# A change to a kernel

A Trainium2 kernel in raw Bass. Each change is traced through the code before it is run; then its result is given, and at the end why.

## The inputs

The reference program's inputs, by name, type and shape:

~~~text
x: float32 [3125, 128]
src: int32 [100000]
dst: int32 [100000]
edge_type_200: int32 [100000]
edge_weight1: float32 [100000, 1]
L0_gnn_V1: float32 [8, 128, 128]
L0_gnn_comp1: float32 [200, 8]
L0_gnn_loop1: float32 [128, 128]
L0_gnn_bias1: float32 [128]
L0_gnn_V2: float32 [8, 128, 128]
L0_gnn_comp2: float32 [200, 8]
L0_gnn_loop2: float32 [128, 128]
L0_gnn_bias2: float32 [128]
L1_gnn_W1: float32 [128, 128]
L1_gnn_b1: float32 [128]
L1_gnn_W2: float32 [128, 128]
L1_gnn_b2: float32 [128]
~~~

## The kernel

This version passes the check below. Parts that the changes do not touch are left out, as marked.

~~~python
from contextlib import ExitStack
import concourse.bass as bass
import numpy as np
from concourse import mybir
ALU = mybir.AluOpType
ACT = mybir.ActivationFunctionType
AX = mybir.AxisListType
F32, F16, BF16, I32, U8 = mybir.dt.float32, mybir.dt.float16, mybir.dt.bfloat16, mybir.dt.int32, mybir.dt.uint8
P = 128
N, D, E, R, NB = 3125, 128, 100000, 200, 8
GROUPS = -(-N // P)
LAST_ROWS = N - (GROUPS - 1) * P
TILES = 784
# ... lines 14 to 24 left out
UNIT_AT.update({at: QUADS + 5 + i for i, at in enumerate(((22, 1), (22, 2), (22, 3), (23, 0), (23, 1), (23, 2), (23, 3), (24, 0), (24, 1)))})
# ... lines 26 to 31 left out
SLOTS_RING = 8
RING = SLOTS_RING * CHUNK
CHUNKS = TILES // CHUNK
CPG = 4
# ... lines 36 to 40 left out
MARGIN = CN + 2
# ... lines 42 to 51 left out
PICKED = 22 * CPG
# ... lines 53 to 56 left out
ET = 8
ET_CHUNKS = TILES // ET
# ... lines 59 to 70 left out
class Chain:
    def __init__(self, eng, sem, base=0):
        self.eng, self.sem, self.at, self.count = eng, sem, base, 0
    def link(self, ins):
        self.at, self.count = self.at + 1, self.count + 1
        ins.then_inc(self.sem, 1)
        self.eng.wait_ge(self.sem, self.at)
# ... lines 78 to 371 left out
class Coefficients:
    def __init__(self, nc, io, t, ctx, name):
# ... lines 374 to 380 left out
        self.onehot_ready, self.product_done, self.coef_ready = sem("onehot_ready"), sem("product_done"), sem("coef_ready")
# ... lines 382 to 387 left out
    def make_onehot(self, eng, m, quarter_m, s):
        after(eng, self.product_done, m - 1)
# ... lines 390 to 394 left out
    def multiply(self, eng, m, s):
# ... lines 396 to 401 left out
        ins.then_inc(self.product_done, 1)
    def scale(self, eng, m, slot=None):
        eng.wait_ge(self.product_done, m + 1)
# ... lines 405 to 438 left out
    def hold(self, act, sem, value):
        if isinstance(value, int) and value <= 0:
            return
        act.wait_ge(sem, value)
        act.sem_inc(self.sem_passed, 1)
# ... lines 444 to 498 left out
        out = t.S[0][:, bass.ds(g, 1), :, :].rearrange("p a b c -> p (a b) c")
        s.activation(out, self.parts[:, :, :], ACT.Copy).then_inc(self.parts_kept, 1)
        if rows_dram is not None:
            self.hold(act, self.parts_kept, 2 * (g + 1))
            act.dma_start(rows_dram[bass.ds(g * P, P), :], one(t.HP[0], g)).then_inc(self.rows_out, 16)
    def dve_x(self, dve, g):
        t, v = self.t, self.nc.vector
        self.k = Chain(dve, self.chain, 8 * g)
        after(dve, self.xs_kept, g)
        dve.wait_ge(self.out_done, g + 1)
        v.tensor_tensor(self.xs[:, :], self.bank(g)[:, 0:P], one(t.X, g), ALU.add).then_inc(self.xs_ready, 1)
        dve.wait_ge(self.xs_ready, g + 1)
        self.k.link(v.bn_stats(self.stats[:, :], self.xs[:, :]))
        dve.sem_inc(self.sem_passed, 1)
        self.k.link(v.bn_aggr(self.mv[:, :], self.stats[:, :]))
        v.tensor_scalar(self.roots[:, 0:1], self.mv[:, 1:2], EPS, None, ALU.add)
        v.tensor_scalar(self.roots[:, 1:2], t.deg[:, bass.ds(g, 1)], 1.0, None, ALU.add).then_inc(self.var_ready, 1)
    def dve_norm(self, dve, g):
        t, v, k = self.t, self.nc.vector, self.k
        dve.wait_ge(self.sd_ready, g + 1)
        k.link(v.reciprocal(self.roots[:, :], self.roots[:, :]))
        v.tensor_scalar(t.dinv[:, bass.ds(g, 1)], self.roots[:, 1:2], 1.0, None, ALU.mult)
        k.link(v.tensor_scalar(self.r[:, :], self.xs[:, :], self.mv[:, 0:1], self.roots[:, 0:1], ALU.subtract, ALU.mult))
        v.tensor_scalar(self.hn[:, :], self.r[:, :], 0.0, None, ALU.max).then_inc(self.hn_ready, 1)
    def dve_parts(self, dve, g):
        t, v, k = self.t, self.nc.vector, Chain(dve, self.chain, 8 * g + 4)
        after(dve, self.parts_kept, g if self.in_chunks else 2 * g)
        dve.wait_ge(self.w1_done, g + 1)
        k.link(v.tensor_scalar(self.hp[:, :], self.bank(g)[:, P:2 * P], self.roots[:, 1:2], None, ALU.mult))
        split(v, k, self.hp, self.r, self.parts, self.parts_ready)
        assert self.k.count == 4 and k.count == 4
def split(v, k, whole, r, parts, done):
    k.link(v.tensor_scalar(parts[:, 0, :], whole[:, :], 1.0, None, ALU.mult))
    k.link(v.tensor_tensor(r[:, :], whole[:, :], parts[:, 0, :], ALU.subtract))
    k.link(v.tensor_scalar(parts[:, 1, :], r[:, :], 1.0, None, ALU.mult))
    v.tensor_tensor(parts[:, 2, :], r[:, :], parts[:, 1, :], ALU.subtract).then_inc(done, 1)
def relational_layer(nc, io, t, layer, rows_in, rows_out):
    name = f"rel{layer}"
    with ExitStack() as ctx:
        sb = lambda n, s, d: ctx.enter_context(nc.sbuf_tensor(f"{name}_{n}", s, d))
        sem = lambda n: semaphore(nc, t, ctx, f"{name}_{n}")
        ps = lambda n: ctx.enter_context(nc.psum_tensor(f"{name}_{n}", [P, 512], F32))
        idx = [sb(f"idx{i}", [P, n * CHUNK], I32) for i, n in enumerate((2, 2, 4))]
        C = [sb(f"C{i}", [P, CHUNK, NB, TW], F32) for i in range(2)]
        ZT = [sb(f"ZT{i}", [P, NB, ZW], F32) for i in range(2)]
        fin = Finish(nc, t, ctx, name, layer, whole=False)
        ps_z = [ps("ps_z0"), ps("ps_z1")]
        idx_ready = sem("idx_ready")
        ring_even, ring_odd = t.first_in if layer == 0 else (sem("ring_even"), sem("ring_odd"))
        consts_ready, match_ready, c_ready = sem("consts_ready"), sem("match_ready"), sem("c_ready")
        z_done, edges_done, zt_kept = sem("z_done"), sem("edges_done"), sem("zt_kept")
        passed = sem("waits_passed")
        ring = t.ring
        keys, nodes, lows = t.ps_c[:, 0:KEYS], t.ps_c[:, 0:TW], t.ps_c[:, 0:P]
        match = [t.ps_c[:, 256 + i * CHUNK * TW:256 + (i + 1) * CHUNK * TW].rearrange("p (i w) -> p i w", w=TW) for i in range(2)]
        node_ids = t.ps_c[:, 384:384 + SRC_BLOCKS]
        if layer == 0:
            M = [sb(f"M{i}", [P, CHUNK, KEYS], BF16) for i in range(2)]
            lo = [sb(f"lo{i}", [P, CHUNK, P], BF16) for i in range(2)]
            A = [sb(f"A{i}", [P, SRC_BLOCKS, ZW], F16) for i in range(2)]
            ps_a = [ps("ps_a0"), ps("ps_a1")]
            m_ready, m_free, a_done, a_kept = sem("m_ready"), sem("m_free"), sem("a_done"), sem("a_kept")
            deg_done, deg_kept, a_out = sem("deg_done"), sem("deg_kept"), sem("a_out")
            deg_sum, deg_summed = sb("deg_sum", [P, P], F32), sem("deg_summed")
            co = Coefficients(nc, io, t, ctx, name)
            sources, ps_p = 2, [ps("ps_p")]
        else:
            ps_early = t.carried[1]
            early_in, row_in = [sem(f"early_in{s}") for s in range(2)], sem("root_row_in")
            early_done, early_kept = sem("early_done"), sem("early_kept")
            root_row = sb("root_row", [P, QUAD * P], F32)
            roots, roots_t = t.norm[:, 5 * P:5 * P + GROUPS], t.norm[0:GROUPS, 0:P]
            plus_ready, root_ready, roots_turned, roots_kept, roots_out = (sem(n) for n in ("plus_ready", "root_ready", "roots_turned", "roots_kept", "roots_out"))
            sources, ps_p = SOURCES, [ps("ps_p0"), t.carried[0]]
            fin.ps_last = ps_p[PICKED % 2]
        src_row, pick = [sb(f"src_row{i}", [P, P], I32) for i in range(sources)], sb("pick", [P, SRC_BLOCKS, P], BF16)
        h_parts = sb("h_parts", [P, SRC_BLOCKS, 3, P], BF16)
        h_rest = t.dst[:, 0:SPLIT_GROUPS * P].rearrange("p (g n) -> p g n", n=P)
        src_in = [sem(f"src_row_in{i}") for i in range(sources)]
        split_chain, split_done = sem("split_chain"), sem("split_done")
# ... lines 579 to 584 stand in the diff
            eng.wait_ge(s, value)
            eng.sem_inc(passed, 1)
        def groups(eng, body):
            for g in range(4):
                body(g, g % 2)
            ends = (FIRST_EARLY, STATIC) if layer else (GROUPS - 3,)
            for begin, end in zip((4,) + ends, ends):
                loop[0] = begin
                with eng.Fori(begin // 2, end // 2) as pair:
                    for parity in range(2):
                        body(pair * 2 + parity, parity)
            for g in range(ends[-1], GROUPS):
                body(g, g % 2)
        def chunks_of(g):
            return CHUNKS - (GROUPS - 1) * CPG if is_group(g, GROUPS - 1) else CPG
        def makes(g, j):
            return layer == 0 and not (isinstance(g, int) and g * CPG + j + AHEAD >= ET_CHUNKS)
        loop = [0]
        def unit_of(g, j):
            if layer == 0:
                return None
            if isinstance(g, int):
                return UNIT_AT.get((g, j))
            return g - FIRST_EARLY if loop[0] == FIRST_EARLY and j == 2 else None
        def blocks_of(u):
            first = u // QUADS * PASS if isinstance(u, int) else 0
            return first, first + PASS
        def bank(b, n):
            return b[:, 0:n * CN].rearrange("p (a n) -> p a n", n=CN)
        def half_bank(b):
            return b[:, 0:SRC_BLOCKS * HN].rearrange("p (a n) -> p a n", n=HN)
        def first_picks(c):
            return isinstance(c, int) and FIRST_PICK <= c < END_PICK and c % 2 == 1
        def number(g, j):
            return 2 * g - 2 + j // 2
        def gathers(s, late=False):
            return CHUNK if late else CHUNK - (1 if layer == 1 else s % 2)
        def landings(half, s, late=False):
            if layer == 1 and late:
                return PICKED // 2 * (gathers(s) * 16) + (half - PICKED // 2) * (CHUNK * 16)
            if layer == 0 and s % 2 == 1:
                return half * (CHUNK * 16) if isinstance(half, int) and half < 3 else half * (gathers(s) * 16) + 2 * 16
            return half * (gathers(s) * 16)
        @block.gpsimd
        def _(pool):
            g_ = nc.gpsimd
            def stage(which, c):
# ... lines 632 to 644 stand in the diff
                    hold(pool, idx_ready, m * 3 + (s // 2 - 2))
                if not is_end and s in (0, 2, 6):
                    stage({0: 1, 2: 2, 6: 0}[s], c + 2)
                which, start = (s // 2, s % 2) if s < 4 else (2, s - 4)
                for i in range(gathers(s, late)):
                    if isinstance(c, int) and c * CHUNK + i >= GATHERED:
                        break
                    if i == HALF:
                        half_way(c)
                    n = start * CHUNK + i
                    g_.indirect_dma_start(ring[:, s * CHUNK + i, :], None, rows_in,
                                          bass.IndirectOffsetOnAxis(ap=idx[which][:, n:n + 1], axis=0)).then_inc(landed, 16)
            def ahead_of(c, h):
                if layer == 0:
                    begun = {(5, 0): 1, (5, 1): 3, (6, 0): 5, (6, 1): 6, (7, 0): 7, (7, 1): 8}
                    hold(pool, co.product_done, begun.get((c, h), 0))
                elif c == 3:
                    hold(pool, split_done, 4 + h)
                elif c >= 4 and h == 1:
                    hold(pool, picked, 2 * c - 4)
                elif c >= 4:
                    hold(pool, picked if c == 4 else edges_done, 2 if c == 4 else c - 4)
            for c in range(FIRST_TILES // CHUNK if layer == 0 else 0, SLOTS_RING):
                landed = (ring_even, ring_odd)[c % 2]
                hold(pool, landed, landings(c // 2, c))
                if c == SLOTS_RING - 2:
                    stage(0, SLOTS_RING)
                for i in range(c * CHUNK, c * CHUNK + gathers(c)):
                    if i % HALF == 0:
                        ahead_of(c, i // HALF % 2)
                    g_.indirect_dma_start(ring[:, i, :], None, rows_in, bass.IndirectOffsetOnAxis(ap=t.idx[:, i:i + 1], axis=0))\
                      .then_inc(landed, 16)
            rounds = CHUNKS // SLOTS_RING
            with pool.Fori(1, PICKED // SLOTS_RING if layer else rounds) as m:
                for s in range(SLOTS_RING):
                    chunk(m, s)
            if layer == 1:
                for s in range(SLOTS_RING):
                    chunk(PICKED // SLOTS_RING, s, late=True)
            for s in range(CHUNKS % SLOTS_RING):
                chunk(rounds, s, is_end=True, late=layer == 1)
        if layer == 0:
            @block.sync
            def _(sp):
                for m in range(AHEAD):
                    co.load(sp, m, m % 4)
                def load_sources(g, j):
                    k, s = number(g + 1, j), j // 2
                    after(sp, pick_ready, 2 * k - 2)
                    rows = io["src"].rearrange("(a n) -> a n", a=1)
                    sp.dma_start(src_row[s][:, :], rows[:, bass.ds((g * CPG + (CPG + j)) * (CHUNK * P) + (CHUNK - 1) * P, P)].to_broadcast([P, P]))\
                      .then_inc(src_in[s], 16)
                def store_slab(q, parity):
                    sp.dma_start(t.A_dram[bass.ds(q, 1), :, :].rearrange("a p (b n) -> (a p) b n", n=P),
                                 A[parity][:, :, MARGIN:MARGIN + P]).then_inc(a_out, 16)
                def group(g, parity):
                    for j in range(chunks_of(g)):
                        if makes(g, j):
                            co.load(sp, g * CPG + (j + AHEAD), (j + AHEAD) % 4)
                        if j % 2 == 1 and not (isinstance(g, int) and not first_picks((g + 1) * CPG + j)):
                            load_sources(g, j)
                        if j == 1 and not is_group(g, 0):
                            sp.wait_ge(a_kept, (g * CPG + 1) * 2)
                            store_slab(g - 1, 1 - parity)
                groups(sp, group)
                sp.wait_ge(a_kept, HALVES)
                store_slab(GROUPS - 1, (GROUPS - 1) % 2)
                sp.wait_ge(a_out, 16 * GROUPS)
        else:
            @block.sync
            def _(sp):
                def load_sources(k, s):
                    after(sp, pick_ready, 2 * (k - (SOURCES - 1)))
                    rows = io["src"].rearrange("(a n) -> a n", a=1)
                    sp.dma_start(src_row[s][:, :], rows[:, bass.ds(k * (CHUNK * P) + (CHUNK - 1) * P, P)].to_broadcast([P, P]))\
                      .then_inc(src_in[s], 16)
                def load_early(u, s):
                    b0, b1 = blocks_of(u)
                    q = u % QUADS if isinstance(u, int) else u
                    n = quad_slabs(q)
# ... lines 725 to 731 left out
                def group(g, parity):
                    for j in range(chunks_of(g)):
                        c = g * CPG + j
                        if not (isinstance(c, int) and c + (SOURCES - 1) >= PICKED):
# ... lines 736 to 754 left out
        def _(dve):
            v = nc.vector
            if layer == 0:
# ... lines 758 to 760 left out
                for m in range(AHEAD):
                    co.make_onehot(dve, m, m // 4, m % 4)
                    if m:
                        co.scale(dve, m - 1, m - 1)
# ... lines 765 to 777 left out
            def weigh(c, s, slot=0):
                after(dve, edges_done, c - 1)
                if layer == 0:
                    dve.wait_ge(co.coef_ready, c + 1)
# ... lines 782 to 795 left out
            def make_pick(c, s, turn, halves=(0, 1)):
                for h in halves:
# ... lines 798 to 800 left out
                    after(dve, picked, 2 * c + (h - 1))
# ... lines 802 to 804 left out
            def keep_picked(c, s, slot):
                dve.wait_ge(picked, 2 * c + 2)
# ... lines 807 to 836 left out
            def group(g, parity):
                is_first, is_last = is_group(g, 0), is_group(g, GROUPS - 1)
                for j in range(chunks_of(g) if layer == 0 or not is_last else 0):
                    c, s = g * CPG + j, j % 2
                    if makes(g, j):
                        co.make_onehot(dve, c + AHEAD, g + (j + AHEAD) // 4, (j + AHEAD) % 4)
                    if layer == 0:
# ... lines 844 to 849 left out
                        if j % 2 == 0:
                            behind = (g, 1) if j == 2 else (g - 1, 3)
                            if not (isinstance(g, int) and not first_picks(c - 1)):
                                keep_picked(number(*behind), 0, (parity * CPG + j - 1) % SLOTS_RING * CHUNK + CHUNK - 1)
# ... lines 854 to 863 left out
                    picks_on = layer == 1 and not (isinstance(c, int) and c + 2 >= PICKED)
                    if picks_on:
                        make_pick(c + 2, (j + 2) % SOURCES, g + (j + 2) // SOURCES, (0,))
                    if layer == 1 and not (isinstance(c, int) and c + 1 >= PICKED):
                        keep_picked(c + 1, 1 - s, (parity * CPG + j + 1) % SLOTS_RING * CHUNK + CHUNK - 1)
# ... lines 869 to 873 left out
                    if layer == 0 and not (isinstance(c, int) and c + AHEAD - 1 >= ET_CHUNKS):
                        co.scale(dve, c + (AHEAD - 1), (parity * CPG + j + AHEAD - 1) % COEF_RING)
# ... lines 876 to 903 left out
        def _(pe):
# ... lines 905 to 908 left out
            if layer == 0:
                for m in range(AHEAD):
                    co.multiply(pe, m, m % 2)
# ... lines 912 to 930 left out
            def sum_slab(c, s, at):
                keyed = lambda s, i: M[s][:, i, :].rearrange("p (a w) -> p a w", w=TW)
                half_at = (at[0:HALF], at[PE_ROW:PE_ROW + HALF])
                for h in range(2):
# ... lines 935 to 937 left out
                    if h == 0:
                        if not (isinstance(c, int) and c == 0):
                            ins = m_.matmul(into[:, :, 0:1], lo[1 - s][:, CHUNK - 1, :], keyed(1 - s, CHUNK - 1)[:, :, bass.ds(at[CHUNK + 1], 1)],
# ... lines 941 to 943 left out
                    else:
                        m_.matmul(into[:, :, 0:1], lo[s][:, HALF - 1, :], keyed(s, HALF - 1)[:, :, bass.ds(at[PE_ROW + HALF], 1)],
# ... lines 946 to 950 left out
            def sum_edges(g, c, j, at):
# ... lines 952 to 955 left out
                late = layer == 1 and isinstance(c, int) and c >= PICKED
# ... lines 957 to 976 left out
            def pick_rows(c, s):
                after(pe, row_ready, c - 1)
                for h, (b0, n) in enumerate(PICK_HALVES):
# ... lines 980 to 983 left out
                    ins.then_inc(picked, 1)
            def pick_sixth(c, k, which):
# ... lines 986 to 994 left out
                if which == 2:
                    ins.then_inc(picked, 1)
# ... lines 997 to 1004 left out
            def group(g, parity):
                is_first, is_last = is_group(g, 0), is_group(g, GROUPS - 1)
                for j in range(chunks_of(g) if layer == 0 or not is_last else 0):
# ... lines 1008 to 1017 left out
                    at = [pe.snap(r, min_val=0, max_val=limit) for r, limit in zip(regs + half_regs, limits)]
# ... lines 1019 to 1022 left out
                    if layer == 0:
                        sum_slab(c, j % 2, at)
# ... lines 1025 to 1030 left out
                    if makes(g, j):
                        co.multiply(pe, c + AHEAD, j % 2)
                    if picks_here:
                        pick_sixth(nth, j, 1)
                    if layer == 1 and not (isinstance(c, int) and c + 1 >= PICKED):
# ... lines 1036 to 1038 left out
                    s, n = sum_edges(g, c, j, at)
                    first = (parity * CPG + j) * CHUNK
                    for i in range(n):
                        if layer == 1 and i == CHUNK - 1 and not (isinstance(c, int) and c >= PICKED):
# ... lines 1043 to 1047 left out
                        ins = m_.matmul(bank(ps_z[s], NB)[:, :, bass.ds(at[i], TW)], ring[:, first + i, :], C[s][:, i, :, :],
                                        start=False, stop=(i == n - 1))
                    ins.then_inc(z_done, 1)
                    if not (isinstance(c, int) and c == CHUNKS - 1):
                        next_bank(c, s)
                        m_.matmul(bank(ps_z[1 - s], NB)[:, :, 0:1], ring[:, first + CHUNK - 1, :], C[s][:, CHUNK - 1, :, bass.ds(at[CHUNK], 1)],
                                  start=False, stop=False).then_inc(edges_done, 1)
# ... lines 1055 to 1069 left out
            if layer == 1:
                q, parity = GROUPS - 1, (GROUPS - 1) % 2
                places = [[pe.snap(r, min_val=0, max_val=MAX_AT if i < CHUNK else TW - 1) for i, r in enumerate(end)] for end in ends]
                def last_edges(j):
# ... lines 1074 to 1079 left out
                    if j == 0:
                        next_bank(c, s)
                        m_.matmul(bank(ps_z[1 - s], NB)[:, :, 0:1], ring[:, first + CHUNK - 1, :], C[s][:, CHUNK - 1, :, bass.ds(places[j][CHUNK], 1)],
                                  start=False, stop=False).then_inc(edges_done, 1)
# ... lines 1084 to 1109 left out
        def _(act):
# ... lines 1111 to 1113 left out
            def places(g, j, parity, at):
                copies = [(parity, at[0])]
                if j == 0 and not is_group(g, 0):
                    copies.append((1 - parity, at[1]))
                if j == CPG - 1 and not is_group(g, GROUPS - 1):
                    copies.append((1 - parity, at[1]))
                return copies
            def spread_slab(g, j, parity, at, h):
# ... lines 1122 to 1126 left out
                for into, column in places(g, j, parity, at):
                    ins = s_.activation(A[into][:, :, bass.ds(column, HN)], half_bank(ps_a[h]), ACT.Copy)
                ins.then_inc(a_kept, 1)
            def spread(g, j, parity, at, s):
# ... lines 1131 to 1134 left out
                for into, column in places(g, j, parity, at):
# ... lines 1136 to 1149 left out
            def group(g, parity):
                is_first, is_last = is_group(g, 0), is_group(g, GROUPS - 1)
                for j in range(chunks_of(g)):
# ... lines 1153 to 1156 left out
                    at = [act.snap(r, min_val=0, max_val=MARGIN + P) for r in regs + half_regs]
                    if layer == 0:
                        spread_slab(g, j, parity, at[2:4], 0)
                        spread_slab(g, j, parity, at[4:6], 1)
                    if layer == 1 and j == 0 and not (isinstance(g, int) and g < 2):
                        fin.act_hnT(act, g - 2)
                    spread(g, j, parity, at, s)
# ... lines 1164 to 1378 left out
    def hold(self, act, sem, value):
        if isinstance(value, int) and value <= 0:
            return
        act.wait_ge(sem, value)
        act.sem_inc(self.passed, 1)
# ... lines 1384 to 1388 left out
        hold = lambda sem, value: self.hold(act, sem, value)
# ... lines 1390 to 1423 left out
def any_order_coefficients(nc, io, t):
    with ExitStack() as ctx:
        co = Coefficients(nc, io, t, ctx, "any_coef")
        block = ctx.enter_context(nc.Block())
        def chunks(eng, step):
            for m in range(4):
                step(m, 0, m)
            with eng.Fori(1, ET_CHUNKS // 4) as four:
                for s in range(4):
                    step(four * 4 + s, four, s)
            for m in range(ET_CHUNKS // 4 * 4, ET_CHUNKS):
                step(m, m // 4, m % 4)
        @block.sync
        def _(sp):
            chunks(sp, lambda m, quarter_m, s: co.load(sp, m, s))
        @block.tensor
        def _(pe):
            chunks(pe, lambda m, quarter_m, s: co.multiply(pe, m, s % 2))
        @block.vector
        def _(dve):
            def step(m, quarter_m, s):
                co.make_onehot(dve, m, quarter_m, s)
                co.scale(dve, m)
# ... lines 1447 to 1707 left out
def kernel(**inputs):
# ... lines 1709 to 1714 left out
    for name in _INS:
        a = _np.ascontiguousarray(inputs[name])
        arrays[f"in_{name}_dram"] = a
        io[name] = nc.dram_tensor(f"in_{name}_dram", a.shape, _mybir.dt.from_np(a.dtype), kind="ExternalInput").ap()
# ... lines 1719 to 1722 left out
~~~

## The check

Each version is built for the chip and then run in the instruction-level simulator with its race detector on. The run must end, and the outputs must be finite and agree with the reference within bounds. A version can fail by a data race, a semaphore race, a deadlock, NaN or inf, wrong values, a read of memory that it has not written, or a refusal by the build. The simulator fills memory that was never written with NaN and refuses most reads of bytes that still belong to an earlier tile.

## Change 1, to the kernel above

~~~diff
--- before.py
+++ after.py
@@ -579,6 +579,7 @@
         pick_ready, picked, row_ready = sem("pick_ready"), sem("picked"), sem("row_ready")
         block = ctx.enter_context(nc.Block())
         AHEAD = 6
+        LEAD = 3
         def hold(eng, s, value):
             if isinstance(value, int) and value <= 0:
                 return
@@ -632,13 +633,14 @@
                 n = (2, 2, 4)[which] * CHUNK
                 g_.tensor_copy(idx[which][:, :], t.idx[:, bass.ds(c * CHUNK, n)]).then_inc(idx_ready, 1)
             def half_way(c):
+                at = c - LEAD
                 if layer == 0:
-                    hold(pool, co.product_done, c)
+                    hold(pool, co.product_done, at + (AHEAD + 1) if not (isinstance(c, int) and at + (AHEAD + 1) > ET_CHUNKS) else ET_CHUNKS)
                 else:
-                    hold(pool, picked, 2 * c - 10 if not (isinstance(c, int) and 2 * c - 10 > 2 * PICKED) else 2 * PICKED)
+                    hold(pool, picked, 2 * at + 4 if not (isinstance(c, int) and at + 2 > PICKED) else 2 * PICKED)
             def chunk(m, s, is_end=False, late=False):
                 c = m * SLOTS_RING + s
-                hold(pool, edges_done, c - (SLOTS_RING - 1))
+                hold(pool, edges_done, c - LEAD)
                 landed = (ring_even, ring_odd)[s % 2]
                 hold(pool, landed, landings(m * (SLOTS_RING // 2) + s // 2, s, late))
                 if s in (0, 2, 4):
~~~

### Trace

1. Hunks in order.
 - Hunk 1 adds the constant `LEAD = 3` beside `AHEAD = 6` in `relational_layer`.
 - Hunk 2, `half_way(c)`, changes the mid-chunk wait of the gather queue. Layer 0 moves from `product_done >= c` to `at + (AHEAD + 1)`, with `at = c - LEAD`. Layer 1 moves from `picked >= 2 * c - 10` to `2 * at + 4`. Each has a cap that applies only when `c` is a Python int.
 - Hunk 2, `chunk`, changes the entry wait from `edges_done >= c - 7` to `c - 3`. The ring slots, `idx` buffers, landing counts and PSUM banks keep their indices.

2. Sizes. `N = 3125` and `P = 128` give `GROUPS = 25`. With `CPG = 4`, `chunks_of` requires `CHUNKS` between 97 and 100; from `CHUNKS = TILES // CHUNK` and 784 tiles, `CHUNK = 8` and `CHUNKS = 98`. `ET_CHUNKS = 784 // 8 = 98`. `PICKED = 88`. `rounds = 98 // 8 = 12`.

3. Entry wait: does reuse of a ring slot stay safe? Chunk `c` overwrites the slot of chunk `c - 8`. The old wait admitted it once `edges_done` reached `c - 7`; the new value is larger. At `c = 8` it asks for 5 instead of 1. The count rises in chunk order, from `start=False, stop=False).then_inc(edges_done, 1)`, so `hold(pool, edges_done, c - LEAD)` is strictly stronger and opens no overwrite.

4. Can the stronger entry wait starve PE? At `c = 8`, chunks 0 to 7 were issued by the opening loop; PE needs rows of chunks 0 to 4 to reach 5. At `c = 50` it needs chunks through 46, and gathers through 49 precede on the pool queue. At `c = 97` the value is 94, below the final count of edge sums. No cycle appears here.

5. Layer 1 `half_way`. The Fori covers `m = 1..10`, because `PICKED // SLOTS_RING = 11`. At `c = 8` the value is `2 * 5 + 4 = 14`, the two halves of picks 0 to 6. DVE iteration 5 has `keep_picked(c + 1, ...)`, thus pick 6, and that work uses no row of chunk 8. At the last dynamic trip, `c = 87`, the value is 172, under `2 * PICKED = 176`. The late chunks are ints: 88 gives 174, 89 gives 176, and 90 gives `at + 2 = 89 > 88`, so the cap returns 176. Every value is reachable by total count; the left-out PE pick lines cannot be checked further.

6. Layer 0 `half_way`, first and middle trips. The value is `c - 3 + 7 = c + 4`. At `c = 8` it is 12. PE issues products 0 to 5 ahead, then `co.multiply(pe, c + AHEAD, j % 2)` per iteration, so iteration 5 issues product 11, bringing the count to 12. That call precedes the edge sum of iteration 5 and does not need chunk 8. At `c = 50` the value is 54, met in iteration 47. Both are satisfiable.

7. Layer 0, last dynamic trip: does the cap act where it is needed? `pool.Fori(1, ... rounds)` with 12 runs `m = 1..11`. In its body `c = m * SLOTS_RING + s` is a loop expression, so `isinstance(c, int)` is false and the uncapped branch is emitted. At `m = 11, s = 6`, `c = 94` and the value is 98. At `m = 11, s = 7`, `c = 95` and the value is `92 + 7 = 99`.

8. How many increments does `product_done` get? `makes` stops int iterations at `g * CPG + j + AHEAD >= ET_CHUNKS`. Layer 0's PE loop ends at group 22, so its largest product is `21 * 4 + 3 + 6 = 93`; groups 22 onward are ints and stop at product 97. Products 0 to 97 give one `ins.then_inc(self.product_done, 1)` each, consistent with `scale` waiting for `m + 1`. The total is 98. `any_order_coefficients` builds its own `Coefficients` under the name `any_coef`, so it adds nothing. A wait for 99 has no meeting increment.

9. Is that wait actually emitted for slot 7? `gathers(7)` is `CHUNK - 1 = 7` in layer 0, and `if i == HALF` fires within it when `HALF` is half of 8; its definition is left out, but `i // HALF % 2` and the two slab halves agree with 4. The `GATHERED` break also requires an int `c`. So the pool stops halfway through chunk 95. The old value there was 95, reachable.

10. Consequence. The remaining rows of chunk 95, and chunks 96 and 97, are never gathered, so PE cannot finish chunk 95's edges and DVE, ACT and the SP's `a_kept` wait cannot all complete. The int cap at chunks 96 and 97 comes too late. The slot-reuse and layer 1 waits are sound; the unreachable value occurs on every schedule. The forecast is a hang in layer 0 at the last Fori trip, with no earlier fault found.

Verdict before the run: it deadlocks (chance of passing: 4 in 100).

### Result

The version deadlocked.

~~~text
DeadlockException: Deadlock detected!
simulate(): machine quiescent with 8 timeline(s) still parked — deadlock:
  The program has branches, so an instruction said to be still to come may never run.
  Core 0: PL is stuck at I-978 (EventSemaphore, just before kernel.py:657): rel0_product_done (Sem175) is 98 and must be >= 99. Everything found on this core that adds to it has run; PE I-7406 (Matmult, kernel.py:400) is the last in program order.
  Core 0: DVE is stuck at I-2357 (TensorReduce, kernel.py:809): rel0_picked (Sem182) is 91 and must be >= 92. PE I-8043 (Matmult, kernel.py:995) would add 1, but comes 12 instructions after I-8027, where PE is stuck.
  Core 0: PE is stuck at I-8027 (EventSemaphore, just before kernel.py:1050): ring_odd (Sem101) is 5360 and must be >= 5408. PL I-732 (DMACopy, kernel.py:657) adds 16 on each pass of its loop, and PL is stuck in that loop at I-978; 33 more instructions would add to it.
  Core 0: SP is stuck at I-1294 (DMACopy, kernel.py:700): rel0_a_kept (Sem164) is 192 and must be >= 194. ACT I-10267 (Activation, kernel.py:1130) would add 1, but comes 17 instructions after I-10222, where ACT is stuck; 3 more instructions would add to it.
  Core 0: ACT is stuck at I-10222 (EventSemaphore, just before kernel.py:1138): rel0_z_done (Sem157) is 95 and must be >= 96. PE I-8064 (Matmult, kernel.py:1050) would add 1, but comes 20 instructions after I-8027, where PE is stuck; 2 more instructions would add to it.
~~~

## Trying a fix

Steps 7 to 9 found it: PL is stuck at I-978 with `rel0_product_done` at 98, required 99, since `c` 95 misses the int cap. Making round 11 Python ints, as layer 1 has, applies the cap; lowering the target would repeat what the entry wait implies.

~~~diff
--- before.py
+++ after.py
@@ -678,10 +678,9 @@
                       .then_inc(landed, 16)
             rounds = CHUNKS // SLOTS_RING
-            with pool.Fori(1, PICKED // SLOTS_RING if layer else rounds) as m:
+            with pool.Fori(1, PICKED // SLOTS_RING) as m:
                 for s in range(SLOTS_RING):
                     chunk(m, s)
-            if layer == 1:
-                for s in range(SLOTS_RING):
-                    chunk(PICKED // SLOTS_RING, s, late=True)
+            for s in range(SLOTS_RING):
+                chunk(PICKED // SLOTS_RING, s, late=layer == 1)
             for s in range(CHUNKS % SLOTS_RING):
                 chunk(rounds, s, is_end=True, late=layer == 1)
~~~

The loop now covers `m` 1 to 10 in both layers, and chunks 88 to 95 follow as ints. Layer 0 asks for 98 at chunks 94 and 95, which is reachable. Landing counts and index staging stay the same. The int form also enables the `GATHERED` break, likely beyond chunk 95. Layer 1's stronger waits have not run yet, so a hidden fault there is the main remaining risk. Chance of passing: 86 in 100.

The patched version passed the check.

The run confirms that layer 0 gets past chunk 95 and that layer 1's stronger waits hold at `LEAD = 3`; the patched version was not run on a chip. The patch cures the fault: the cap is now emitted. It keeps all of the change and gives up only the loop form of layer 0's chunks 88 to 95. The forecast's placing of `GATHERED` beyond chunk 95 was a guess at a left-out line.

## Why change 1 failed

The rule is that a wait above a semaphore's total count is never met; it comes from the code and the message. Before the change, layer 0's half-way wait asked for `c` itself, at most 97 over all chunks, so a total of 98 covered it and it needed no cap. A chip would hang too (not run): the Trainium skill's page "Debugging Trainium Hangs" lists unsatisfiable semaphore waits as a cause.

The trace in hindsight. The trace's forecast was right, and by the right cause. Step 7 decided it, finding 99 because the cap needs a Python int; step 8 supplied the total. Both hold, as do layer 1's values of 14, 172, 174 and 176 in step 5. One clause of step 4 is false for layer 0: the opening loop there starts at `FIRST_TILES // CHUNK`, and `landings` counts eight gathers each for chunks 1 and 3, where that loop would issue seven, so the earliest chunks were issued before it; the step's conclusion stands. Step 9 rested on the left-out `HALF`; the message settles it at 4, since `ring_odd` is 5360 = 5296 + 64, four gathers of 16 from chunk 95. Step 5 left the PE pick lines unseen; the patched version passes with `LEAD = 3`, so layer 1's waits are met in that run.

To carry over. When a wait inside a hardware loop is moved ahead by a constant, compute its value at the loop's last trip against the semaphore's total increments, and check whether a cap guarded by `isinstance(c, int)` is emitted there at all.
